# A change to a kernel

A Trainium2 kernel in Tile for eight cores. Each change is traced through the code before it is run; then its result is given, and at the end why.

## The inputs

From the reference program:

~~~python
kernel_name = 'mk_adaln_d1_jaxref_r8_443441'
~~~

The reference program's inputs, by name, type and shape, before any split over the cores:

~~~text
L0_attn_hidden_states: bfloat16 [8, 512, 128]
L0_attn_Wq: bfloat16 [128, 1024]
L0_attn_Wk: bfloat16 [128, 1024]
L0_attn_Wv: bfloat16 [128, 1024]
L0_attn_Wo: bfloat16 [1024, 128]
L0_attn_rel_bias: bfloat16 [32, 16]
L0_ffn_Wg: bfloat16 [8, 128]
L0_ffn_W1: bfloat16 [8, 352, 128]
L0_ffn_W2: bfloat16 [8, 352, 128]
L0_ffn_W3: bfloat16 [8, 128, 352]
L0_c: bfloat16 [8, 128]
L0_wmod: bfloat16 [128, 768]
~~~

## The kernel

This version passes the check below.

~~~python
import numpy as np
from concourse import mybir
import concourse.bass as bass
F = mybir.dt.float32
FR = mybir.dt.float32r
BF = mybir.dt.bfloat16
U32 = mybir.dt.uint32
A = mybir.AluOpType
AF = mybir.ActivationFunctionType
AX = mybir.AxisListType
S, D, H, DK, E, HID = 512, 128, 16, 64, 8, 352
NB, MAXD = 32, 128
SHIFT = 20.0
NEARW = 474
GL = 601
RL = 1023
def input_shard_spec():
    ax = ("core_a", "core_b", "hbm")
    return {"L0_attn_hidden_states": (ax, None, None), "L0_c": (ax, None)}
def _bucket(rp):
    rp = np.asarray(rp)
    nb = NB // 2
    ret = (rp > 0).astype(np.int32) * nb
    a = np.abs(rp)
    me = nb // 2
    f = np.maximum(a, 1).astype(np.float32)
    large = me + (np.log(f / np.float32(me)) / np.float32(np.log(MAXD / me)) * np.float32(nb - me)).astype(np.int32)
    large = np.minimum(large, nb - 1)
    return ret + np.where(a < me, a, large)
def _consts():
    n = np.arange(GL)
    oh = np.zeros((NB, GL), np.float32)
    oh[_bucket(383 - n), n] += 1.0
    oh[15] -= 1.0
    dl = np.zeros((NB, 128), np.float32)
    dl[31] += 1.0
    dl[15] -= 1.0
    rel = np.concatenate([oh, dl], 1)
    sel = np.zeros((E, E, 128), np.float32)
    for e in range(E):
        sel[e, e] = 1.0
    return rel, sel.reshape(E, E * 128), np.eye(128, dtype=np.float32)
EBW = {
    0: {0: (0, 218), 1: (0, 256), 2: (0, 256), 3: None},
    1: {0: None, 1: (0, 90), 2: (0, 218), 3: (0, 256)},
}
def kernel(tc, ins, outs):
    nc = tc.nc
    rel_np, sel_np, eye_np = _consts()
    rel_d = nc.inline_tensor(rel_np, name="c_rel")
    eye_d = nc.inline_tensor(eye_np, name="c_eye")
    rel2 = np.zeros((NB, RL), np.float32)
    rel2[_bucket(S - 1 - np.arange(RL)), np.arange(RL)] = 1.0
    rel2_d = nc.inline_tensor(rel2, name="c_rel2")
    bex = nc.dram_tensor("bias_rows", [8, 2, 128, RL - 127], F)
    rscr = nc.dram_tensor("r_scratch", [H, RL], F)
    gscr = nc.dram_tensor("g_scratch", [H, GL], F)
    x_in, c_in = ins["L0_attn_hidden_states"], ins["L0_c"]
    PE, ACT, DVE, POOL = (
        mybir.EngineType.PE,
        mybir.EngineType.Activation,
        mybir.EngineType.DVE,
        mybir.EngineType.Pool,
    )
    with tc.sbuf_pool(name="sb", bufs=1) as sb, tc.sbuf_pool(name="wk", bufs=1) as wk, tc.sbuf_pool(
        name="nz", bufs=2
    ) as nz, tc.sbuf_pool(name="fw", bufs=3) as fw, tc.psum_pool(
        name="ps", bufs=1
    ) as ps, tc.sbuf_pool(name="ebp", bufs=3) as ebp, tc.sbuf_pool(name="pp", bufs=5) as pp:
        SP = mybir.EngineType.SP
        EVERY = {PE, ACT, DVE, POOL, SP}
        pro = tc.manual_schedule(engines=EVERY)
        pro.__enter__()
        c_b = sb.tile([128, 1], BF, name="c_b")
        nc.scalar.dma_start(c_b[:], c_in[0:1, :].rearrange("o d -> d o"))
        x_b = sb.tile([128, 4, 128], BF, name="x_b")
        nc.sync.dma_start(x_b[:].rearrange("p (h c) d -> p h c d", h=2), x_in[0].rearrange("(h p c) d -> p h c d", h=2, c=2))
        wmod_b = sb.tile([128, 768], BF, name="wmod_b")
        nc.scalar.dma_start(wmod_b[:], ins["L0_wmod"][:, :])
        nc.scalar.preload_act_table_set("silu_and_others")
        eye = sb.tile([128, 128], F, name="eye")
        nc.sync.dma_start(eye[:], eye_d[:, :])
        relc = sb.tile([NB, GL + 128], F, name="relc")
        nc.gpsimd.dma_start(relc[:], rel_d[:, :])
        rb_b = sb.tile([NB, H], BF, name="rb_b")
        nc.gpsimd.dma_start(rb_b[:], ins["L0_attn_rel_bias"][:, :])
        wq = sb.tile([128, 1024], BF, name="wq")
        nc.sync.dma_start(wq[:], ins["L0_attn_Wq"][:, :])
        wkk = sb.tile([128, 1024], BF, name="wkk")
        nc.sync.dma_start(wkk[:], ins["L0_attn_Wk"][:, :])
        wv = sb.tile([128, 1024], BF, name="wv")
        nc.sync.dma_start(wv[:], ins["L0_attn_Wv"][:, :])
        warm = sb.tile([128, S], BF, name="warm")
        nc.vector.memset(warm[:], 0.0)
        shiftc = sb.tile([128, 1], F, name="shiftc")
        nc.vector.memset(shiftc[:], -SHIFT)
        epsc = sb.tile([128, 1], F, name="epsc")
        nc.vector.memset(epsc[:], 1e-5)
        nhalf = sb.tile([128, 2], F, name="nhalf")
        nc.vector.memset(nhalf[:], -0.5)
        addc = sb.tile([128, 4], F, name="addc")
        nc.vector.memset(addc[:, 0:4:2], 0.0)
        nc.vector.memset(addc[:, 1:4:2], 1.0)
        vt = sb.tile([128, 4, 8, 3, 64], FR, name="vt")
        nc.gpsimd.memset(vt[:, :, :, 1, :].bitcast(F), 1.0)
        iot = sb.tile([128, 2, E], F, name="iot")
        for e in range(E):
            nc.gpsimd.memset(iot[:, :, e], float(e))
        modv = sb.tile([128, 4], F, name="modv")
        gB = sb.tile([128, 128], F, name="gB")
        clow = sb.tile([128, H], F, name="clow")
        ot = sb.tile([128, 8, S], FR, name="ot")
        x2 = sb.tile([128, 4, 128], F, name="x2")
        def gtile(shape, name, dt=F):
            return ps.tile(shape, dt, name=name, tag="g", bufs=3)
        wps = ps.tile([128, S], F, name="wps", tag="m")
        def warmup(n):
            for _ in range(n):
                nc.tensor.matmul(wps[:], warm[:, 0:128], warm[:], start=True, stop=True)
        sc = wk.tile([128, 1], F, name="sc")
        nc.scalar.activation(sc[:], c_b[:], AF.Silu)
        nc.scalar.preload_act_table_set("natural_log_exp_and_others")
        scp = wk.tile([128, 2], BF, name="scp")
        nc.vector.tensor_copy(scp[:, 0:1], sc[:])
        st = wk.tile([128, 4, 6], F, name="st")
        mv = wk.tile([128, 4, 2], F, name="mv")
        for c in range(4):
            nc.vector.bn_stats(st[:, c, :], x_b[:, c, :])
        nc.vector.tensor_tensor(scp[:, 1:2], sc[:], scp[:, 0:1], op=A.subtract)
        for c in range(4):
            nc.vector.bn_aggr(mv[:, c, :], st[:, c, :])
        rs = wk.tile([128, 4], F, name="rs")
        nc.scalar.activation(rs[:], mv[:, :, 1], AF.Ln, bias=epsc[:, 0:1])
        rstd = wk.tile([128, 4], F, name="rstd")
        nc.scalar.activation(rstd[:], rs[:], AF.Exp, scale=-0.5)
        rb = wk.tile([NB, H], F, name="rb")
        nc.vector.tensor_copy(rb[:], rb_b[:])
        warmup(9)
        mp = gtile([128, 512], "mp")
        for n, i in enumerate((0, 1, 3, 4)):
            for k in range(2):
                nc.tensor.matmul(
                    mp[:, n : n + 1], wmod_b[:, i * 128 : (i + 1) * 128], scp[:, k : k + 1], start=(k == 0), stop=(k == 1)
                )
        xh = wk.tile([128, 4, 128], F, name="xh", tag="xh")
        h32 = wk.tile([128, S], F, name="h32", tag="h32")
        hh = sb.tile([128, S], BF, name="hh")
        hl = sb.tile([128, S], BF, name="hl")
        hhr = sb.tile([128, S], BF, name="hhr")
        hlr = sb.tile([128, S], BF, name="hlr")
        hTs = []
        for c in range(4):
            nc.vector.tensor_scalar(xh[:, c, :], x_b[:, c, :], mv[:, c, 0:1], rstd[:, c : c + 1], op0=A.subtract, op1=A.mult)
            if c == 1:
                nc.vector.tensor_tensor(modv[:], mp[:, 0:4], addc[:], op=A.add)
            if c % 2 == 0:
                hTs.append(gtile([128, 256], "hT"))
            nc.tensor.transpose(hTs[-1][:, c % 2 * 128 : c % 2 * 128 + 128], xh[:, c, :], eye[:])
        for h in range(2):
            cols = slice(h * 256, h * 256 + 256)
            nc.scalar.activation(
                h32[:, cols].rearrange("d (p c) -> d c p", c=2),
                hTs[h][:].rearrange("d (c p) -> d c p", c=2),
                AF.Identity,
                bias=modv[:, 0:1],
                scale=modv[:, 1:2],
            )
            nc.vector.tensor_copy(hh[:, cols], h32[:, cols])
            nc.vector.tensor_tensor(hl[:, cols], h32[:, cols], hh[:, cols], op=A.subtract)
        warmup(4)
        nc.scalar.copy(hhr[:], hh[:, ::-1])
        nc.vector.tensor_copy(hlr[:], hl[:, ::-1])
        gsb = wk.tile([H, GL], F, name="gsb")
        def bias_table():
            for lo, hi in ((0, 301), (301, GL)):
                gps = gtile([H, 301], "gps")
                nc.tensor.matmul(gps[:, 0 : hi - lo], rb[:], relc[:, lo:hi], start=True, stop=True)
                nc.scalar.activation(gsb[:, lo:hi], gps[:, 0 : hi - lo], AF.Exp)
            nc.sync.dma_start(gscr[:, :], gsb[:])
        vtc = sb.tile([128, 2, 8, 2, 64], FR, name="vtc")
        def low_table():
            mp2 = gtile([128, H], "mp2")
            nc.tensor.matmul(mp2[:], relc[:, GL : GL + 128], rb[:], start=True, stop=True)
            nc.scalar.activation(clow[:], mp2[:], AF.Exp)
            for a in range(2):
                nc.gpsimd.tensor_copy(
                    vtc[:, a, :, 1 - a, :],
                    clow[:].rearrange("p (i a) -> p a i", a=2)[:, a, :].unsqueeze(2).to_broadcast([128, 8, 64]),
                )
        gaT = sb.tile([128, 1], F, name="gaT")
        scB = wk.tile([128, 2, 128], BF, name="scB")
        def gate_rows():
            for k in range(2):
                nc.gpsimd.tensor_copy(scB[:, k, :], scp[:, k : k + 1].to_broadcast([128, 128]))
        def gate_vectors():
            mp3 = gtile([128, 129], "mp3")
            for k in range(2):
                nc.tensor.matmul(
                    mp3[:, 0:128], scB[:, k, :], wmod_b[:, 5 * 128 : 6 * 128], start=(k == 0), stop=(k == 1), skip_group_check=True
                )
            for k in range(2):
                nc.tensor.matmul(
                    mp3[:, 128:129], wmod_b[:, 2 * 128 : 3 * 128], scp[:, k : k + 1], start=False, stop=(k == 1), skip_group_check=True
                )
            sg2 = wk.tile([128, 129], F, name="sg2")
            nc.vector.tensor_scalar(sg2[:], mp3[:], 0.0, 2.0, op0=A.is_ge, op1=A.mult)
            gn_ = wk.tile([128, 129], F, name="gn_")
            nc.vector.tensor_scalar(gn_[:], mp3[:], -1.0, 0.25, op0=A.mult, op1=A.max)
            nc.vector.tensor_tensor(gn_[:], gn_[:], mp3[:], op=A.max)
            nc.vector.scalar_tensor_tensor(gB[:], sg2[:, 0:128], -1.0, gn_[:, 0:128], op0=A.add, op1=A.mult)
            nc.vector.scalar_tensor_tensor(gaT[:], sg2[:, 128:129], -1.0, gn_[:, 128:129], op0=A.add, op1=A.mult)
        def load_eb(i):
            t = ebp.tile([128, 2, NEARW], F, name="eb")
            g0 = gscr[2 * i : 2 * i + 2, :]
            nc.sync.dma_start(t[:], bass.AP(tensor=g0.tensor, offset=g0.offset, ap=[[1, 128], [GL, 2], [1, NEARW]]))
            return t
        wo_b = sb.tile([128, 8, 128], BF, name="wo_b")
        wg_b = sb.tile([E, 128], BF, name="wg_b")
        w3t = sb.tile([128, 3, E, 128], BF, name="w3t")
        w3b = sb.tile([128, E, HID], BF, name="w3b")
        w1t = sb.tile([128, E * HID + 32], BF, name="w1t")
        w2t = sb.tile([128, E * HID + 32], BF, name="w2t")
        wo_r = sb.tile([128, 8, 128], FR, name="wo_r")
        eyeb = sb.tile([128, 128], BF, name="eyeb")
        wgf = wk.tile([E, 128], F, name="wgf")
        sel8 = wk.tile([64, 4, 2, 64], F, name="sel8", tag="h32")
        zr = wk.tile([64, 64], F, name="zr")
        def late_loads(n):
            if n == 2:
                nc.sync.dma_start(wo_b[:], ins["L0_attn_Wo"].rearrange("(c p) d -> p c d", p=128))
                nc.sync.dma_start(wg_b[:], ins["L0_ffn_Wg"][:, :])
            if n == 4:
                nc.sync.dma_start(w3b[:], ins["L0_ffn_W3"].rearrange("e d h -> d e h"))
            if n == 6:
                nc.sync.dma_start_transpose(w1t[:, 0 : E * HID], ins["L0_ffn_W1"].rearrange("e h d -> (e h) d"))
            if n == 8:
                nc.sync.dma_start_transpose(w2t[:, 0 : E * HID], ins["L0_ffn_W2"].rearrange("e h d -> (e h) d"))
        def late_prep(n):
            if n == 2:
                gate_rows()
            if n == 3:
                nc.gpsimd.memset(w1t[:, E * HID :], 0.0)
                nc.gpsimd.memset(w2t[:, E * HID :], 0.0)
                nc.gpsimd.tensor_copy(eyeb[:], eye[:])
                nc.gpsimd.tensor_copy(wgf[:], wg_b[:])
                nc.gpsimd.memset(zr[:], 1.0)
                nc.gpsimd.memset(onec[:], 1.0)
            if n in (12, 13):
                b = n - 12
                for a in range(2):
                    c0 = 32 * b + a * 4
                    nc.gpsimd.tensor_copy(
                        sel8[32 * b : 32 * b + 8, :, a, :],
                        eye[32 * b : 32 * b + 8, c0 : c0 + 4].unsqueeze(2).to_broadcast([8, 4, 64]),
                    )
            if n == 8:
                nc.gpsimd.tensor_copy(wo_r[:, 0:4, :], wo_b[:, 0:4, :])
            if n == 9:
                nc.gpsimd.tensor_copy(wo_r[:, 4:8, :], wo_b[:, 4:8, :])
        qk_hi = sb.tile([128, 8, 2, S], BF, name="qk_hi")
        qk_lo = sb.tile([128, 8, 2, S], BF, name="qk_lo")
        NQ = S // 2
        def proj_qk(i):
            for m, (w, hs_) in enumerate(((wq, (hh, hl)), (wkk, (hhr, hlr)))):
                pj = gtile([128, S], "prj")
                for n in range(2):
                    nc.tensor.matmul(pj[:], w[:, i * 128 : (i + 1) * 128], hs_[n][:], start=(n == 0), stop=(n == 1))
                nc.scalar.copy(qk_hi[:, i, m, :], pj[:])
                nc.vector.tensor_tensor(qk_lo[:, i, m, :], pj[:], qk_hi[:, i, m, :], op=A.subtract)
        def proj_v(j, half):
            pj = gtile([128, S], "prv")
            rev = slice((3 - j) * 128, (4 - j) * 128)
            for n, src in enumerate((hhr, hlr)):
                nc.tensor.matmul(pj[:], src[:, rev], wv[:, half * 512 : (half + 1) * 512], start=(n == 0), stop=(n == 1))
            srcv = pj[:].rearrange("p (h u d) -> p h u d", u=2, d=64)
            dst = vt[:, j, half * 4 : half * 4 + 4, 0:3:2, :]
            if j % 2:
                nc.vector.tensor_copy(dst, srcv)
            else:
                nc.scalar.copy(dst, srcv)
            if j == 3:
                hs_ = slice(half * 4, half * 4 + 4)
                for a in range(2):
                    nc.gpsimd.tensor_tensor(
                        vtc[:, a, hs_, a, :],
                        vt[:, 3, hs_, 2 * a, :].bitcast(F),
                        clow[:].rearrange("p (i a) -> p a i", a=2)[:, a, hs_].unsqueeze(2).to_broadcast([128, 4, 64]),
                        op=A.mult,
                    )
        Ps, pvt, ozt = {}, {}, {}
        later = []
        JU = {0: ((0, 1), (2, 3)), 1: ((1, 2), (3, 0))}
        def scores(s, u):
            h, i = s
            q0 = h * NQ
            sp = psa.tile([128, 2, 2, NQ], F, name="sp", tag="sp", bufs=2)
            P = pp.tile([128, 2, 2, NQ], FR, name="P")
            for g, j in enumerate(JU[h][u]):
                for n, (kk, qq) in enumerate(((qk_hi, qk_hi), (qk_lo, qk_hi), (qk_hi, qk_lo))):
                    for a in range(2):
                        r = slice(a * 64, a * 64 + 64)
                        nc.tensor.matmul(
                            sp[:, a, g, :],
                            kk[r, i, 1, (3 - j) * 128 : (4 - j) * 128],
                            qq[r, i, 0, q0 : q0 + NQ],
                            start=(n == 0 and g == 0),
                            stop=(n == 2),
                            skip_group_check=True,
                        )
            nc.scalar.activation(P[:], sp[:], AF.Exp, bias=shiftc[:, 0:1], scale=0.25)
            for g, j in enumerate(JU[h][u]):
                if EBW[h][j]:
                    w = EBW[h][j][1]
                    m0 = q0 - 128 * j + 256
                    args = (P[:, :, g, 0:w], P[:, :, g, 0:w].bitcast(F), ebs[s][:, :, m0 : m0 + w])
                    if (h, j) in ((0, 1), (1, 3)) or (s, j) == ((1, 7), 2):
                        later.append((u, args))
                    else:
                        nc.gpsimd.tensor_tensor(*args, op=A.mult)
            Ps[s, u] = P
        def late_mults(us=(0, 1)):
            for u, args in later:
                if u in us:
                    nc.vector.tensor_tensor(*args, op=A.mult)
            later[:] = [x for x in later if x[0] not in us]
        def pv(s):
            h, i = s
            t = gtile([128, 2, NQ], "pv") if s == SL[15] else ps.tile([128, 2, NQ], F, name="pv", tag="m")
            for u in range(2):
                P = Ps.pop((s, u))
                for g, j in enumerate(JU[h][u]):
                    for a in range(2):
                        nc.tensor.matmul(
                            t[:, a, :],
                            (vtc[:, a, i, :, :] if (h, j) == (0, 3) else vt[:, j, i, a : a + 2, :]).rearrange("p u d -> p (u d)"),
                            P[:, a, g, :],
                            start=(u == 0 and g == 0 and a == 0),
                            stop=(u == 1 and g == 1),
                            skip_group_check=True,
                        )
            pvt[s] = t
        def slot_no(s):
            return s[0] * 8 + s[1]
        def evac(s):
            t = pvt.pop(s)
            k = slot_no(s)
            if k % 2 == 0:
                ozt[k // 2] = nz.tile([128, 2, 2, NQ], F, name="oz", bufs=2)
            oz = ozt[k // 2]
            nc.vector.tensor_copy(oz[:, k % 2], t[:])
            for a in range(2):
                z = 64 - a * 64
                row = oz[z : z + 1, k % 2, a, :].rearrange("o (x y) -> o x y", x=4)
                if k >= 14:
                    p0 = (k - 14) * 32 + a * 4
                    nc.sync.dma_start(zr[p0 : p0 + 4, :], row)
                nc.sync.dma_start(zc[k * 8 + a * 4 : k * 8 + a * 4 + 4, :], row)
        def recip():
            nc.vector.reciprocal(zr[:], zr[:])
        def spread(k):
            r = slice((k - 14) * 32, (k - 14) * 32 + 8)
            rz = ps.tile([128, 4, NQ // 4], F, name="rz", tag="m")
            for x in range(4):
                nc.tensor.matmul(
                    rz[:, x, :],
                    sel8[r, x, :, :].rearrange("p a d -> p (a d)"),
                    zr[r, :],
                    start=(x == 0),
                    stop=True,
                    skip_group_check=True,
                )
            norm_scale(k, rz[:].rearrange("p x y -> p (x y)"))
        def norm_scale(k, rz, eng=None):
            h, i = SL[k]
            oz = ozt[k // 2]
            for a in range(2):
                r = slice(a * 64, a * 64 + 64)
                (eng or nc.vector).tensor_tensor(
                    ot[r, i, h * NQ : (h + 1) * NQ].rearrange("k (c p) -> k p c", c=2),
                    oz[r, k % 2, a, :].rearrange("k (p c) -> k p c", c=2),
                    rz[r, :].rearrange("k (p c) -> k p c", c=2),
                    op=A.mult,
                )
        lnzs = {}
        def norm_ln(k):
            oz = ozt[k // 2]
            lnz = nz.tile([128, 2, NQ], F, name="lnz", bufs=2)
            for a in range(2):
                o, z = a * 64, 64 - a * 64
                nc.scalar.activation(lnz[o : o + 64, :, :], oz[z : z + 64, :, a, :], AF.Ln)
            lnzs[k] = lnz
        def norm_exp(k):
            nc.scalar.activation(lnzs[k][:], lnzs[k][:], AF.Exp, scale=-1.0)
        def norm_pair_scale(k):
            for j in range(2):
                norm_scale(k + j, lnzs[k][:, j, :])
        zc = sb.tile([128, NQ // 4], F, name="zc")
        okz = sb.tile([128, 1], F, name="okz")
        okb = sb.tile([H, 1], F, name="okb")
        onec = sb.tile([128, 1], F, name="onec")
        flag = sb.tile([1, 1], mybir.dt.int32, name="flag")
        def in_range(ok, src, lo, hi, shape, name, tag):
            g1 = wk.tile(shape, F, name=name, tag=tag)
            nc.vector.tensor_scalar(g1[:], src[:], lo, None, op0=A.is_ge)
            nc.vector.scalar_tensor_tensor(g1[:], src[:], hi, g1[:], op0=A.is_le, op1=A.mult)
            nc.vector.tensor_reduce(ok[:], g1[:], axis=AX.X, op=A.min)
        def bias_check():
            in_range(okb, gsb, float(np.exp(-30.0)), float(np.exp(30.0)), [H, GL], "gbs", "xh")
        def z_check():
            in_range(okz, zc, 2.0**-60, 2.0**60, [128, NQ // 4], "gzs", "gzs")
        def z_count():
            t = gtile([1, 1], "cnt")
            nc.tensor.matmul(t[:], okz[:], onec[:], start=True, stop=False)
            nc.tensor.matmul(t[:], okb[:], onec[0:H, :], start=False, stop=True)
            nc.vector.tensor_scalar(flag[:], t[:], 128.0 + H - 0.5, None, op0=A.is_lt)
        aos = {}
        def wo_part(h, lo, hi):
            if lo == 0:
                aos[h] = gtile([128, NQ], "ao")
            ao = aos[h]
            for i in range(lo, hi):
                nc.tensor.matmul(ao[:], wo_r[:, i, :], ot[:, i, h * NQ : (h + 1) * NQ], start=(i == 0), stop=(i == 7))
        def wo_done(h):
            ao = aos[h]
            aoT = nz.tile([128, NQ], F, name="tmp", tag="tmp")
            nc.vector.tensor_scalar(aoT[:], ao[:], gaT[:, 0:1], None, op0=A.mult)
            aos[h] = aoT
        def wo_mm(h):
            wo_part(h, 0, 8)
            wo_done(h)
        h2f = sb.tile([128, S], F, name="h2f")
        h2b = sb.tile([128, S], BF, name="h2b")
        wgT = wk.tile([128, E], F, name="wgT")
        def wg_prep():
            t = gtile([128, E], "wgp")
            nc.tensor.transpose(t[:], wgf[:], eye[0:E, 0:E])
            nc.vector.tensor_copy(wgT[:], t[:])
        xh2s, lns = {}, {}
        wts = sb.tile([128, 4, E], F, name="wts")
        def ln2_a(h):
            aoT = aos.pop(h)
            cs = slice(2 * h, 2 * h + 2)
            at = gtile([128, 2, 128], "at")
            for c in range(2):
                nc.tensor.transpose(at[:, c, :], aoT[:, c * 128 : (c + 1) * 128], eye[:])
            nc.vector.tensor_tensor(x2[:, cs, :], at[:], x_b[:, cs, :], op=A.add)
            st = nz.tile([128, 2, 6], F, name="st2")
            mv = nz.tile([128, 2, 2], F, name="mv2")
            for c in range(2):
                nc.vector.bn_stats(st[:, c, :], x2[:, 2 * h + c, :])
                nc.vector.bn_aggr(mv[:, c, :], st[:, c, :])
            rs = nz.tile([128, 2], F, name="rs2")
            nc.vector.tensor_scalar(rs[:], mv[:, :, 1], 1e-5, None, op0=A.add)
            rstd = nz.tile([128, 2], F, name="rstd2")
            lns[h] = (mv, rs, rstd)
        def ln2_r(h, act=False):
            mv, rs, rstd = lns.pop(h)
            if act:
                nc.scalar.activation(rs[:], rs[:], AF.Ln)
                nc.scalar.activation(rstd[:], rs[:], AF.Exp, scale=-0.5)
            else:
                nc.gpsimd.tensor_tensor(rstd[:], rs[:], nhalf[:], op=A.pow)
            xh2 = nz.tile([128, 2, 128], F, name="xh2", bufs=1)
            for c in range(2):
                (nc.vector if act else nc.gpsimd).tensor_scalar(
                    xh2[:, c, :], x2[:, 2 * h + c, :], mv[:, c, 0:1], rstd[:, c : c + 1], op0=A.subtract, op1=A.mult
                )
            xh2s[h] = xh2
        def ln2_b(h):
            xh2 = xh2s.pop(h)
            t = gtile([128, NQ], "hT2")
            for c in range(2):
                nc.tensor.transpose(t[:, c * 128 : (c + 1) * 128], xh2[:, c, :], eye[:])
            hs_ = slice(h * NQ, (h + 1) * NQ)
            nc.vector.tensor_scalar(h2f[:, hs_], t[:], modv[:, 3:4], modv[:, 2:3], op0=A.mult, op1=A.add)
            nc.scalar.activation(h2b[:, hs_], t[:], AF.Identity, bias=modv[:, 2:3], scale=modv[:, 3:4])
        rts = {}
        def router_a(h):
            t = gtile([128, 2, E], "scp2")
            for c in range(2):
                nc.tensor.matmul(
                    t[:, c, :], h2f[:, h * NQ + c * 128 : h * NQ + (c + 1) * 128], wgT[:], start=True, stop=True
                )
            rts[h] = t
        def router_b(h):
            t = rts.pop(h)
            scs = nz.tile([128, 2, E], F, name="scs")
            nc.vector.tensor_copy(scs[:], t[:])
            m8 = nz.tile([128, 2, 8], F, name="m8")
            i8 = nz.tile([128, 2, 8], U32, name="i8")
            for c in range(2):
                nc.vector.max(m8[:, c, :], scs[:, c, :])
                nc.vector.max_index(i8[:, c, :], m8[:, c, :], scs[:, c, :])
            idf = nz.tile([128, 2, 2], F, name="idf")
            nc.gpsimd.tensor_copy(idf[:], i8[:, :, 0:2])
            mk0 = nz.tile([128, 2, E], F, name="mk0")
            mk1 = nz.tile([128, 2, E], F, name="mk1")
            nc.vector.tensor_tensor(mk0[:], iot[:], idf[:, :, 0:1].to_broadcast([128, 2, E]), op=A.is_equal)
            nc.vector.tensor_tensor(mk1[:], iot[:], idf[:, :, 1:2].to_broadcast([128, 2, E]), op=A.is_equal)
            mk = nz.tile([128, 2, E], F, name="mk")
            nc.gpsimd.tensor_tensor(mk[:], mk0[:], mk1[:], op=A.add)
            nc.gpsimd.tensor_tensor(wts[:, 2 * h : 2 * h + 2, :], mk[:], scs[:], op=A.mult)
        chunks = [(e, u, h0, min(128, HID - h0)) for e in range(E) for u, h0 in enumerate((0, 128, 256))]
        sgs, acts, ys = {}, {}, {}
        def gate(h, k):
            gt = pf.tile([128, 2, NQ], F, name="gt", tag="gt", bufs=2)
            for n in range(2):
                e, u, h0, hs = chunks[2 * k + n]
                col = e * HID + h0
                nc.tensor.matmul(
                    gt[:, n, :], w1t[:, col : col + 128], h2b[:, h * NQ : (h + 1) * NQ], start=True, stop=True, skip_group_check=True
                )
            sg = fw.tile([128, 2, NQ], BF, name="sg")
            nc.scalar.activation(sg[:], gt[:], AF.Silu)
            sgs[h, k] = sg
        def upm(h, k):
            ut = pf.tile([128, 2, NQ], F, name="ut", tag="ut", bufs=2)
            for n in range(2):
                e, u, h0, hs = chunks[2 * k + n]
                col = e * HID + h0
                nc.tensor.matmul(
                    ut[:, n, :], w2t[:, col : col + 128], h2b[:, h * NQ : (h + 1) * NQ], start=True, stop=True, skip_group_check=True
                )
            act = fw.tile([128, 2, NQ], BF, name="act")
            nc.vector.tensor_tensor(act[:], ut[:], sgs.pop((h, k))[:], op=A.mult)
            acts[h, k] = act
        def ymm(h, k):
            act = acts.pop((h, k))
            for n in range(2):
                e, u, h0, hs = chunks[2 * k + n]
                if u == 0:
                    ys[h] = gtile([128, 2, 128], "y")
                y = ys[h]
                for c in range(2):
                    nc.tensor.matmul(
                        y[:, c, :],
                        act[0:hs, n, c * 128 : (c + 1) * 128],
                        w3t[0:hs, u, e, :],
                        start=(u == 0 and c == 0),
                        stop=(u == 2),
                        skip_group_check=True,
                    )
                if u == 2:
                    combine(h, e, y)
        def combine(h, e, y):
            wt = wts[:, 2 * h : 2 * h + 2, :]
            xs = x2[:, 2 * h : 2 * h + 2, :]
            if e == E - 1 or (h == 1 and e in (3, 6)):
                for c in range(2):
                    nc.vector.scalar_tensor_tensor(
                        mine[:, h, c, :] if e == E - 1 else xs[:, c, :],
                        y[:, c, :],
                        wt[:, c, e : e + 1],
                        xs[:, c, :],
                        op0=A.mult,
                        op1=A.add,
                    )
            else:
                yw = fw.tile([128, 2, 128], F, name="yw")
                for c in range(2):
                    nc.scalar.activation(yw[:, c, :], y[:, c, :], AF.Identity, scale=wt[:, c, e : e + 1])
                nc.gpsimd.tensor_tensor(xs, xs, yw[:], op=A.add)
        def w3_group(u):
            t = gtile([128, E, 128], "w3p", BF)
            hs = min(128, HID - 128 * u)
            for e in range(E):
                nc.tensor.transpose(t[0:hs, e, :], w3b[:, e, 128 * u : 128 * u + hs], eyeb[:])
            nc.vector.tensor_tensor(
                w3t[0:hs, u, :, :], t[0:hs, :, :], gB[0:hs, :].unsqueeze(1).to_broadcast([hs, E, 128]), op=A.mult
            )
        def slow_attention():
            rt = pp.tile([128, 2, 2, NQ], FR, name="P")
            oh2 = rt[0:NB, :, :, :].rearrange("p a b c -> p (a b c)").bitcast(F)[:, 0:RL]
            nc.sync.dma_start(oh2, rel2_d[:, :])
            gt2 = pp.tile([128, 2, 2, NQ], FR, name="P")
            tb = gt2[0:H, :, :, :].rearrange("p a b c -> p (a b c)").bitcast(F)[:, 0:RL]
            for lo, hi in ((0, 512), (512, RL)):
                t = gtile([H, 512], "rtab")
                nc.tensor.matmul(t[:, 0 : hi - lo], rb[:], oh2[:, lo:hi], start=True, stop=True)
                nc.vector.tensor_copy(tb[:, lo:hi], t[:, 0 : hi - lo])
            nc.sync.dma_start(rscr[:, :], tb)
            r0 = rscr[0:1, :]
            nc.sync.dma_start(
                bex.rearrange("i a p n -> p (i a) n"),
                bass.AP(tensor=r0.tensor, offset=r0.offset, ap=[[1, 128], [RL, H], [1, RL - 127]]),
            )
            with tc.For_i(0, 8, 1) as i:
                vs_t = pp.tile([128, 4, 1, 3, 64], FR, name="P")
                nc.vector.tensor_copy(vs_t[:], vt[:, :, bass.ds(i, 1), :, :].bitcast(F))
                qs_t = pp.tile([128, 2, 1, 2, S], BF, name="P")
                nc.vector.tensor_copy(qs_t[:, 0], qk_hi[:, bass.ds(i, 1), :, :])
                nc.vector.tensor_copy(qs_t[:, 1], qk_lo[:, bass.ds(i, 1), :, :])
                for a in range(2):
                    for c in range(4):
                        slow_block(i, a, c, vs_t, qs_t)
        def slow_block(i, a, c, vs_t, qs_t):
            r = slice(a * 64, a * 64 + 64)
            bt = pp.tile([128, 2, 2, NQ], FR, name="P")
            bias = bt[:, 0, :, :].rearrange("p a b -> p (a b)").bitcast(F)
            sc_t = bt[:, 1, :, :].rearrange("p a b -> p (a b)").bitcast(F)
            pt_t = pp.tile([128, 2, 2, NQ], FR, name="P")
            pT = pt_t[:, 0, :, :].rearrange("p a b -> p (a b)")
            d = bass.ds(i, 1)
            nc.sync.dma_start(bias, bex[d, a, :, 128 * c : 128 * c + S].rearrange("o p n -> (o p) n"))
            t = gtile([128, S], "ssc")
            for n, (kk, qq) in enumerate(((0, 0), (1, 0), (0, 1))):
                nc.tensor.matmul(
                    t[:],
                    qs_t[r, qq, 0, 0, c * 128 : (c + 1) * 128],
                    qs_t[r, kk, 0, 1, :],
                    start=(n == 0),
                    stop=(n == 2),
                )
            nc.vector.scalar_tensor_tensor(sc_t, t[:], 0.25, bias, op0=A.mult, op1=A.add)
            mx = nz.tile([128, 4], F, name="smx")
            nc.vector.tensor_reduce(mx[:, 0:1], sc_t, axis=AX.X, op=A.max)
            nc.vector.tensor_scalar(mx[:, 1:2], mx[:, 0:1], -1.0, None, op0=A.mult)
            nc.scalar.activation(bias, sc_t, AF.Exp, bias=mx[:, 1:2])
            nc.vector.tensor_reduce(mx[:, 2:3], bias, axis=AX.X, op=A.add)
            nc.vector.reciprocal(mx[:, 3:4], mx[:, 2:3])
            nc.vector.tensor_scalar(bias, bias, mx[:, 3:4], None, op0=A.mult)
            tt = gtile([128, 4, 128], "spt")
            for n in range(4):
                nc.tensor.transpose(tt[:, n, :], bias[:, n * 128 : (n + 1) * 128], eye[:])
            nc.vector.tensor_copy(pT, tt[:].rearrange("p a b -> p (a b)"))
            o = gtile([128, 128], "spo")
            for n in range(4):
                nc.tensor.matmul(
                    o[:],
                    vs_t[:, 3 - n, 0, a : a + 2, :].rearrange("p u d -> p (u d)"),
                    pT[:, n * 128 : (n + 1) * 128],
                    start=(n == 0),
                    stop=(n == 3),
                )
            h, lo = c // 2, (c % 2) * 64
            nc.vector.tensor_copy(
                ot[r, d, h * NQ : (h + 1) * NQ].rearrange("k o (c p) -> k (o p) c", c=2)[:, lo : lo + 64, :],
                o[r, :].rearrange("k (p c) -> k p c", c=2),
            )
        mine = sb.tile([128, 2, 2, 128], BF, name="mine")
        def ffn_step(h, k):
            if k == 0 and h == 1:
                for m in range(2):
                    gate(h, m)
                for m in range(2):
                    upm(h, m)
            if k + 2 < 12:
                gate(h, k + 2)
                upm(h, k + 2)
            ymm(h, k)
        def slow_ffn():
            with tc.For_i(0, E, 1) as e:
                y = gtile([128, 2, 128], "sy")
                for u in range(3):
                    hs = min(128, HID - 128 * u)
                    t = pf.tile([128, 2, NQ], F, name="sgt", tag="gt", bufs=2)
                    for n, w in enumerate((w1t, w2t)):
                        nc.tensor.matmul(
                            t[0:hs, n, :],
                            w[:, bass.ds(e * HID + 128 * u, hs)],
                            h2b[:, 0:NQ],
                            start=True,
                            stop=True,
                            skip_group_check=True,
                        )
                    sg = fw.tile([128, 2, NQ], BF, name="sg")
                    nc.scalar.activation(sg[0:hs, 0, :], t[0:hs, 0, :], AF.Silu)
                    act = fw.tile([128, 2, NQ], BF, name="act")
                    nc.vector.tensor_tensor(act[0:hs, 0, :], t[0:hs, 1, :], sg[0:hs, 0, :], op=A.mult)
                    for c in range(2):
                        nc.tensor.matmul(
                            y[:, c, :],
                            act[0:hs, 0, c * 128 : (c + 1) * 128],
                            w3t[0:hs, u, bass.ds(e, 1), :].rearrange("p o n -> p (o n)"),
                            start=(u == 0 and c == 0),
                            stop=(u == 2),
                            skip_group_check=True,
                        )
                for c in range(2):
                    nc.vector.scalar_tensor_tensor(
                        x2[:, c, :], y[:, c, :], wts[:, c, bass.ds(e, 1)], x2[:, c, :], op0=A.mult, op1=A.add
                    )
            nc.vector.tensor_copy(mine[:, 0, :, :], x2[:, 0:2, :])
        every = [sb.tile([128, 8, 256], BF, name=f"every{h}") for h in range(2)]
        def exchange(h):
            with tc.collective(replica_groups=[list(range(8))], shared_outs=[every[h][:]], sems=1) as cc:
                (recv,) = cc.sems
                cc.remote_dma_broadcast_einops(
                    every[h][:],
                    mine[:, h, :, :].rearrange("p c d -> p (c d)"),
                    remote_sem=recv,
                    repeat="R p f -> S p R f",
                )
                cc.wait_inc(recv, 16, acquire=[every[h][:]])
            nc.sync.dma_start(
                outs[0][:, h * NQ : (h + 1) * NQ, :].rearrange("r (p c) d -> p r (c d)", c=2), every[h][:]
            )
        pro.__exit__(None, None, None)
        SL = [(h, i) for h in range(2) for i in range(8)]
        psa_cm = tc.psum_pool(name="psa", bufs=1)
        psa = psa_cm.__enter__()
        ebs = {}
        dums = wk.tile([128, 1], F, name="dums")
        with tc.manual_schedule(engines={PE, ACT, POOL, SP}):
            proj_qk(0)
            bias_table()
            ebs[0, 0] = load_eb(0)
            ebs[0, 1] = load_eb(1)
            proj_qk(1)
            low_table()
            for j in range(4):
                proj_v(j, 0)
            dve = tc.manual_schedule(engines={DVE})
            dve.__enter__()
            for n in range(16):
                s = SL[n]
                if n + 2 < 16:
                    ebs[SL[n + 2]] = load_eb(SL[n + 2][1])
                late_loads(n)
                if n == 15:
                    norm_ln(12)
                    norm_exp(12)
                scores(s, 0)
                scores(s, 1)
                if n == 15:
                    nc.scalar.activation(dums[:], shiftc[:], AF.Silu)
                    late_mults((0,))
                if n < 6:
                    proj_qk(n + 2)
                if 1 <= n < 5:
                    proj_v(n - 1, 1)
                if n >= 1:
                    pv(SL[n - 1])
                    if n == 15:
                        late_mults()
                    evac(SL[n - 1])
                late_prep(n)
                late_mults()
                if 3 <= n < 14 and n % 2:
                    norm_ln(n - 3)
                if 4 <= n < 15 and n % 2 == 0:
                    norm_exp(n - 4)
                    norm_pair_scale(n - 4)
                if n == 2:
                    bias_check()
                if n == 5:
                    gate_vectors()
                if n in (6, 7, 8):
                    w3_group(n - 6)
                if n == 9:
                    wg_prep()
                if n == 11:
                    wo_mm(0)
                if n == 12:
                    ln2_a(0)
                if n == 13:
                    ln2_r(0, True)
                if n == 14:
                    ln2_b(0)
                if n == 15:
                    router_a(0)
            psa_cm.__exit__(None, None, None)
            pf_cm = tc.psum_pool(name="pf", bufs=1)
            pf = pf_cm.__enter__()
            for m in range(2):
                gate(0, m)
            pv(SL[15])
            evac(SL[15])
            norm_scale(12, lnzs[12][:, 0, :], nc.gpsimd)
            for m in range(2):
                upm(0, m)
            router_b(0)
            norm_scale(13, lnzs[12][:, 1, :], nc.gpsimd)
            for k in range(12):
                ffn_step(0, k)
                if k == 1:
                    wo_part(1, 0, 4)
                if k == 3:
                    recip()
                    wo_part(1, 4, 6)
                if k == 4:
                    spread(14)
                    spread(15)
                    z_check()
                if k == 5:
                    wo_part(1, 6, 8)
                    wo_done(1)
                if k == 6:
                    ln2_a(1)
                    ln2_r(1)
                    z_count()
                if k == 8:
                    unsafe = nc.values_load(flag[0:1, 0:1], min_val=0, max_val=1)
                if k == 9:
                    ln2_b(1)
                if k == 10:
                    router_a(1)
                    router_b(1)
            dve.__exit__(None, None, None)
            with tc.If(unsafe > 0):
                slow_attention()
                for h in range(2):
                    wo_mm(h)
                    ln2_a(h)
                    ln2_r(h)
                    ln2_b(h)
                    router_a(h)
                    router_b(h)
                slow_ffn()
            exchange(0)
            for k in range(12):
                ffn_step(1, k)
            exchange(1)
        pf_cm.__exit__(None, None, None)
~~~

## The check

Each version is built for the chip and then run in the instruction-level simulator with its race detector on. The run must end, and the outputs must be finite and agree with the reference within bounds. A version can fail by a data race, a semaphore race, a deadlock, NaN or inf, wrong values, a read of memory that it has not written, or a refusal by the build. The simulator fills memory that was never written with NaN and refuses most reads of bytes that still belong to an earlier tile. Tile gives a tile its slot at its first write; tiles of one tag take their slots in the order in which the code first writes them, while other ready work may be reordered; a deadlock over slots is found when the kernel is built.

## Change 1, to the kernel above

~~~diff
--- before.py
+++ after.py
@@ -357,19 +357,21 @@
                 nc.sync.dma_start(zc[k * 8 + a * 4 : k * 8 + a * 4 + 4, :], row)
         def recip():
             nc.vector.reciprocal(zr[:], zr[:])
-        def spread(k):
-            r = slice((k - 14) * 32, (k - 14) * 32 + 8)
-            rz = ps.tile([128, 4, NQ // 4], F, name="rz", tag="m")
-            for x in range(4):
-                nc.tensor.matmul(
-                    rz[:, x, :],
-                    sel8[r, x, :, :].rearrange("p a d -> p (a d)"),
-                    zr[r, :],
-                    start=(x == 0),
-                    stop=True,
-                    skip_group_check=True,
-                )
-            norm_scale(k, rz[:].rearrange("p x y -> p (x y)"))
+        def spread():
+            rz = ps.tile([128, 2, 4, NQ // 4], F, name="rz", tag="m")
+            for k in range(2):
+                r = slice(k * 32, k * 32 + 8)
+                for x in range(4):
+                    nc.tensor.matmul(
+                        rz[:, k, x, :],
+                        sel8[r, x, :, :].rearrange("p a d -> p (a d)"),
+                        zr[r, :],
+                        start=(k == 0 and x == 0),
+                        stop=True,
+                        skip_group_check=True,
+                    )
+            for k in range(2):
+                norm_scale(14 + k, rz[:, k, :, :].rearrange("p x y -> p (x y)"))
         def norm_scale(k, rz, eng=None):
             h, i = SL[k]
             oz = ozt[k // 2]
@@ -462,7 +464,7 @@
                 nc.gpsimd.tensor_tensor(rstd[:], rs[:], nhalf[:], op=A.pow)
             xh2 = nz.tile([128, 2, 128], F, name="xh2", bufs=1)
             for c in range(2):
-                (nc.vector if act else nc.gpsimd).tensor_scalar(
+                nc.vector.tensor_scalar(
                     xh2[:, c, :], x2[:, 2 * h + c, :], mv[:, c, 0:1], rstd[:, c : c + 1], op0=A.subtract, op1=A.mult
                 )
             xh2s[h] = xh2
@@ -473,7 +475,7 @@
                 nc.tensor.transpose(t[:, c * 128 : (c + 1) * 128], xh2[:, c, :], eye[:])
             hs_ = slice(h * NQ, (h + 1) * NQ)
             nc.vector.tensor_scalar(h2f[:, hs_], t[:], modv[:, 3:4], modv[:, 2:3], op0=A.mult, op1=A.add)
-            nc.scalar.activation(h2b[:, hs_], t[:], AF.Identity, bias=modv[:, 2:3], scale=modv[:, 3:4])
+            nc.vector.tensor_copy(h2b[:, hs_], h2f[:, hs_])
         rts = {}
         def router_a(h):
             t = gtile([128, 2, E], "scp2")
@@ -772,29 +774,30 @@
             router_b(0)
             norm_scale(13, lnzs[12][:, 1, :], nc.gpsimd)
             for k in range(12):
+                if k == 2:
+                    recip()
                 ffn_step(0, k)
                 if k == 1:
                     wo_part(1, 0, 4)
+                if k == 2:
+                    wo_part(1, 4, 6)
                 if k == 3:
-                    recip()
-                    wo_part(1, 4, 6)
+                    spread()
                 if k == 4:
-                    spread(14)
-                    spread(15)
-                    z_check()
-                if k == 5:
                     wo_part(1, 6, 8)
                     wo_done(1)
-                if k == 6:
+                if k == 5:
                     ln2_a(1)
                     ln2_r(1)
+                    z_check()
+                if k == 6:
                     z_count()
+                if k == 7:
+                    ln2_b(1)
                 if k == 8:
                     unsafe = nc.values_load(flag[0:1, 0:1], min_val=0, max_val=1)
+                    router_a(1)
                 if k == 9:
-                    ln2_b(1)
-                if k == 10:
-                    router_a(1)
                     router_b(1)
             dve.__exit__(None, None, None)
             with tc.If(unsafe > 0):
~~~

### Trace

1. Hunks in order.
 - `spread`: two `rz` tiles [128,4,64] become one [128,2,4,64] fp32 tile, tag "m" (bufs=1). Eight matmuls from `sel8`/`zr` rows 0..7 and 32..39 write it, then two `norm_scale` calls (slots 14, 15) read it.
 - `ln2_r`: the `xh2` `tensor_scalar` always runs on Vector.
 - `ln2_b`: `h2b` comes from a Vector `tensor_copy` of `h2f`, not a ScalarE activation of PSUM.
 - FFN loop: `recip` moves before step 2; `wo_part(1,4,6)` to 2; `spread` to 3; `wo_part(1,6,8)`/`wo_done` to 4; `ln2_a`/`ln2_r`/`z_check` to 5; `z_count` stays at 6; `ln2_b` to 7; `router_a` to 8; `router_b` to 9.

2. Size of the new `rz`: 2*4*64 = 512 fp32 = 2048 bytes, exactly one bank. Tag "m" already held `wps` [128,512] and `pv` [128,2,256], both 2048 bytes. The slot does not grow, and each 64-column output lies inside the bank. The sum of the PSUM pools is unchanged.

3. Flags in `spread`: only (k=0,x=0) has `start`. It clears the bank's bits over all four quadrants, because the output has 2*64 = 128 partitions. The following seven matmuls write columns 64..127, 128..191 and so on to 448..511, each for the first time, so each finds its bits clear and overwrites. Values are right if the writes execute one after another.

4. Do those eight writes execute one after another? For k=0, `r = slice(0, 8)`: stationary `sel8[0:8,...]` and moving `zr[0:8,:]` start at partition 0, with K=8, so row tile 0. For k=1, `r = slice(32, 40)`: both operands start at partition 32, so row tile 32. The Trainium skill's TensorE page takes the row position from the SBUF start partition and says that matmuls in distinct row groups run concurrently, starting about 4 ns apart. Issue order therefore does not separate (k=0,x=3) from (k=1,x=0).

5. Do they meet in one bank? (k=0,x=3) writes columns 192..255 and (k=1,x=0) writes columns 256..319 of the same 2048-byte tile, on the same 128 partitions. Disjoint columns do not help: the skill's PSUM page says that two TensorE writes from different row tiles into one bank and quadrant collide, and that software must synchronise them. The columns per matmul are 64, well above the 4 at which the error was measured.

6. Does Tile insert an order here? Between two TensorE instructions in one tensor it gives queue order only, which is insufficient across row tiles in one bank. The lines contain no reader between `rz[:, 0, 3, :]` and `rz[:, 1, 0, :]`: both `norm_scale` calls follow the first `k` loop. In the old code, `spread(15)` allocated a new "m" tile from the single slot, so its first matmul waited for the Vector reads in `norm_scale(14, ...)`, which themselves waited for the first matmuls. That wait left with the block. The finding is a PSUM bank conflict.

7. Is a comparable pattern elsewhere harmless, which would question this reading? `scores` alternates `r` between rows 0..63 and 64..127, but writes `sp[:, a, g, :]` of a [128,2,2,256] tile; the `a` stride is 2*256*4 = 2048 bytes, so each row tile has its own bank. `slow_block` uses one `a` per `ssc` tile. `z_count` mixes K=128 with K=16 at row 0; the full-height matmul occupies all rows, so it is not a pair of disjoint row tiles. The new `spread` is the only place that puts disjoint row tiles into one bank.

8. `recip` before `ffn_step(0,2)`: `zr` rows 0..7 come from the DMAs of `evac(SL[14])`, rows 32..39 from `evac(SL[15])`, both written before the loop; the other rows hold the 1.0 of the memset at n=3. `recip` covers [64,64] in place, and the matmuls at step 3 follow it. Every byte is written and tracked.

9. `wo_part(1,4,6)` at step 2 reads `ot[:, 4:6, 256:512]`, slots 12 and 13, written by the two GpSimd `norm_scale` calls before the loop. `wo_part(1,6,8)` at step 4 reads slots 14 and 15 from `spread()` at step 3. Producers come first in both.

10. Could the "g" slots (3) deadlock? First-write order: y0, y1, ao, y2, y3, at, y4, cnt, y5, hT2, scp2, y6, y7. Taken in rotation: y2 takes y0's slot (combined at step 1), y3 takes y1's (step 2), at takes ao's (`wo_done`, step 4), y4 takes y2's (step 4), cnt takes y3's (step 5), y5 takes at's (read at step 5), hT2 takes y4's (step 7, in `ymm` before `ln2_b`), scp2 takes cnt's (step 6), y6 takes y5's (step 8), y7 takes hT2's. Each release is earlier in code than the write that needs it. `rz` in "m" follows `pv(SL[14])`, already evacuated. No cycle.

11. `xh2` on Vector: at step 5 it needs `rstd` from the GpSimd `pow`. GpSimd work queued before that includes the three instructions of `router_b(0)`, fed by Vector work before the loop, earlier scales, and adds of `yw`, fed by ACT from `y` tiles of steps up to 5, whose `act` inputs Vector produced earlier. No cycle. Operands are SBUF fp32 on 128 partitions; legal.

12. `h2b` from `h2f`: same Vector engine, a tracked read-after-write, fp32 to bf16 SBUF copy. The formula matches the removed activation, `t*modv3 + modv2`. `gate(1,...)` reads it only after the loop, and `gate(0,0)` after n=14. This closes.

13. `z_check` at 5 reads all of `zc`, written by sixteen `evac` calls before the loop, and gives `okz` before `z_count` at 6; `values_load` at 8 reads `flag` after that. `router_a` at 8 reads `h2f` of step 7, and `router_b` at 9 pops `rts[1]`. The order holds.

14. Weighing: the moves and Vector replacements close. The merged `rz` tile does not: row tiles 0 and 32 write one bank on the same quadrants with nothing between them, on every run of `spread`. Arithmetic alone would be right, so the expected first failure is the race check reporting a PSUM bank conflict between the k=0 and k=1 matmuls. The residual uncertainty is whether the simulator models row-tile concurrency.

Verdict before the run: it fails with a data race (chance of passing: 20 in 100).

### Result

The version failed with a data race.

~~~text
concourse.bass_interp.WorkerRaceCondition: Worker process crashed during simulation: 1 (exit code 1), 2 (exit code 1), 3 (exit code 1), 4 (exit code 1), 5 (exit code 1), 6 (exit code 1), 7 (exit code 1), 8 (exit code 1)
Worker 1 raised bass_rust.PsumBankConflict: PSUM bank conflict (core 0): PE WRITE(rz_1441) and the earlier PE WRITE(rz_1441) both use PSUM bank 0, partitions 0-31, and nothing orders them: the earlier instruction is PE instruction #1202 and engine PE is only synchronized with PE instructions through #1156. PSUM collision: two Tensor Engine matmuls from different row tiles (stationary operands at SBUF partitions 0 and 32, tiling mode 32x128) write the same PSUM bank quadrant (partitions 0-127 and 0-127) without ordering. The PE array runs different row tiles of one tiling mode concurrently; on  [cut]
Prior Instruction I-1445 :  PE Matmult out=[dt.float32@rz_1441_set+192:[[512, 128], [1, 64]]] in=[dt.float32@zr_247_set:[[64, 8], [1, 64]], dt.float32@sel8_246_set+384:[[512, 8], [1, 128]]] start_tensor_calc=False stop_tensor_calc=True tile_size=(32, 128) tile_position=(0, 0)  layer=timed_kernel
Current Instruction I-1446 :  PE Matmult wait:S[DMAHW5_88]>=128 out=[dt.float32@rz_1441_set+256:[[512, 128], [1, 64]]] in=[dt.float32@zr_247_set+2048:[[64, 8], [1, 64]], dt.float32@sel8_246_set+16384:[[512, 8], [1, 128]]] start_tensor_calc=False stop_tensor_calc=True tile_size=(32, 128) tile_position=(32, 0)  layer=timed_kernel
Prior Instruction Traceback:
File "kernel.py", line 785, in kernel
spread()
File "kernel.py", line 365, in spread
nc.tensor.matmul(
~~~

## Trying a fix

Steps 5 and 6 found it: offsets +192 (row tile 0) and +256 (row tile 32) are `rz[:, 0, 3, :]` and `rz[:, 1, 0, :]` in one bank, unordered. Each row tile needs its own bank; an "ut" slot supplies one without reordering tag "g".

~~~diff
--- before.py
+++ after.py
@@ -359,18 +359,21 @@
             nc.vector.reciprocal(zr[:], zr[:])
         def spread():
-            rz = ps.tile([128, 2, 4, NQ // 4], F, name="rz", tag="m")
+            rz = [
+                ps.tile([128, 4, NQ // 4], F, name="rz", tag="m"),
+                pf.tile([128, 4, NQ // 4], F, name="rz1", tag="ut", bufs=2),
+            ]
             for k in range(2):
                 r = slice(k * 32, k * 32 + 8)
                 for x in range(4):
                     nc.tensor.matmul(
-                        rz[:, k, x, :],
+                        rz[k][:, x, :],
                         sel8[r, x, :, :].rearrange("p a d -> p (a d)"),
                         zr[r, :],
-                        start=(k == 0 and x == 0),
+                        start=(x == 0),
                         stop=True,
                         skip_group_check=True,
                     )
             for k in range(2):
-                norm_scale(14 + k, rz[:, k, :, :].rearrange("p x y -> p (x y)"))
+                norm_scale(14 + k, rz[k][:].rearrange("p x y -> p (x y)"))
         def norm_scale(k, rz, eng=None):
             h, i = SL[k]
~~~

Two live tiles never share a bank, and each `start` at x=0 clears only its own bank. The 1024-byte `rz1` fits the 2048-byte "ut" slot, so PSUM stays at eight banks. At step 3 it follows `ut` of k=5 and needs the slot of k=4, whose Vector read precedes both scales; `ut` of k=6 follows. No slot cycle appears. The remaining risk is a second fault in the moved Vector work, which the trace closes. Chance of passing: 88 in 100.

The patched version passed the check.

The run confirms that two `rz` tiles in two banks remove the conflict and that the moved steps around them pass together; no chip ran the patched version. It cures the fault: neither row tile waits for the other. It gives up the single `rz` tile and lends an "ut" slot, so `ut` of k=6 waits for the Vector read of k=5 and `ut` of k=7 for the slot 15 scale. The "ut" choice over tag "g" was not tested by itself.

## Why change 1 failed

The rule is in the PSUM page of the Trainium skill: two TensorE writes from different row tiles of one tiling mode may not meet unsynchronised in one bank and quadrant, and disjoint columns do not help. Before the change, the single "m" slot made the second tile wait for the Vector reads of the first. A chip would be harmed: the skill measured error 1004 at four or more columns per matmul, and these write 64.

The trace in hindsight. Steps 4 to 6 decided it, and they hold: the two row tiles, their columns in one bank, and the slot wait that the change removed. The result settles the doubt left in step 14: the simulator does model row-tile concurrency. The failing run left the moves after `spread` and the outputs unjudged. The patched version keeps them all and passed, which agrees with steps 8 to 13, though no run tested one of those moves alone.

To carry over. When matmuls write one PSUM bank, as after a merge of separate PSUM tiles, compare the SBUF start partitions of their operands: different row tiles of one tiling mode that write the same quadrant need separate banks, or a wait or an explicit drain between them, even with disjoint columns.
